# A change to a kernel

A Trainium2 kernel in raw Bass. Each change is traced through the code before it is run; then its result is given, and at the end why.

## The inputs

From the reference program:

~~~python
kernel_name = 'mk_conv_preact_d4_conv_nchw256_r4_1f32fe'
~~~

The reference program's inputs, by name, type and shape:

~~~text
x: float32 [16, 64, 16, 16]
L0_conv_pre_w: float32 [64, 64]
L0_conv_pre_b: float32 [64]
L0_conv_pre_gn_g: float32 [64]
L0_conv_pre_gn_b: float32 [64]
L0_conv_sp_w1: float32 [64, 16]
L0_conv_sp_b1: float32 [16]
L0_conv_sp_w2: float32 [16, 16]
L0_conv_sp_b2: float32 [16]
L0_conv_alpha_w: float32 [16, 24]
L0_conv_alpha_b: float32 [24]
L0_conv_mu_w: float32 [16, 24]
L0_conv_mu_b: float32 [24]
L0_conv_sigma_w: float32 [16, 24]
L0_conv_sigma_b: float32 [24]
L0_conv_mix_w: float32 [16, 24]
L0_conv_mix_b: float32 [24]
L0_conv_gate_w: float32 [16, 4]
L0_conv_gate_b: float32 [4]
L0_conv_post_w: float32 [64, 64]
L0_conv_post_b: float32 [64]
L0_conv_post_gn_g: float32 [64]
L0_conv_post_gn_b: float32 [64]
L1_conv_W_in: float32 [296, 64]
L1_conv_conv_w: float32 [160, 1, 3, 3]
L1_conv_conv_b: float32 [160]
L1_conv_dt_bias: float32 [8]
L1_conv_A_log: float32 [8]
L1_conv_D: float32 [8]
L1_conv_ln_g: float32 [128]
L1_conv_ln_b: float32 [128]
L1_conv_W_out: float32 [64, 128]
L2_conv_Wq: float32 [64, 64]
L2_conv_bq: float32 [64]
L2_conv_Wk: float32 [64, 64]
L2_conv_bk: float32 [64]
L2_conv_Wv: float32 [64, 64]
L2_conv_bv: float32 [64]
L2_conv_Wo: float32 [64, 64]
L2_conv_bo: float32 [64]
L3_conv_weight: float32 [64, 64, 3, 3]
L3_conv_bias: float32 [64]
L3_conv_off_w: float32 [18, 64, 3, 3]
L3_conv_off_b: float32 [18]
L3_conv_mask_w: float32 [9, 64, 3, 3]
L3_conv_mask_b: float32 [9]
~~~

## The kernel

This version passes the check below. Parts that the changes do not touch are left out, as marked.

~~~python
from contextlib import ExitStack
import numpy as np
import concourse.bass as bass
from concourse import mybir
F32 = mybir.dt.float32
BF16 = mybir.dt.bfloat16
ALU = mybir.AluOpType
ACT = mybir.ActivationFunctionType
AX = mybir.AxisListType
B, C, H, W = 16, 64, 16, 16
N = H * W
P = 128
NP = B // 2
# ... lines 14 to 17 left out
HP, WP = H + 2, W + 2
W3 = 3
NH2, HD2 = 8, 8
NQ = B // 4
def ds(start, size):
    return bass.ds(start, size)
class Memory:
    semaphores = None
    def __init__(self, nc, name):
        self.nc, self.name, self.ctx = nc, name, ExitStack()
# ... lines 28 to 32 left out
    def sb(self, name, shape, dt=F32):
        return self.ctx.enter_context(self.nc.sbuf_tensor(f"{self.name}_{name}", shape, dt))
    def ps(self, name, shape, dt=F32):
        return self.ctx.enter_context(self.nc.psum_tensor(f"{self.name}_{name}", shape, dt))
    def sem(self, name):
        return Memory.semaphores.enter_context(self.nc.semaphore(f"{self.name}_{name}"))
    def sems(self, names):
        return [self.sem(n) for n in names.split()]
class Steps:
    def __init__(self, eng, sem, n=0):
        self.eng, self.sem, self.n = eng, sem, n
    def __call__(self, ins):
        ins.then_inc(self.sem, 1)
        self.n += 1
        self.eng.wait_ge(self.sem, self.n)
    def free(self, ins):
        ins.then_inc(self.sem, 1)
        self.n += 1
    def settle(self):
        self.eng.wait_ge(self.sem, self.n)
class NormSignals:
    def __init__(self, mem):
        self.own, self.stats_ready, self.mean_ready, self.sp_ready, self.spread_ready, self.var_ready, self.sd_ready = (
            mem.sems("norm_own norm_stats norm_mean norm_sp norm_spread norm_var norm_sd"))
        self.norms = self.own_steps = 0
class GroupNorm:
# ... lines 59 to 61 left out
        self.turn = signals.norms
        self.avg, self.mean, self.spread = avg, mean, spread
        self.bn, self.mv = mem.sb(name + "_bn", [P, NP, 6]), mem.sb(name + "_mv", [P, NP, 2])
        self.d, self.sp, self.var, self.sd, self.scale, self.shift = (
            mem.sb(f"{name}_{n}", [P, NP]) for n in ("d", "sp", "var", "sd", "scale", "shift"))
    def vector(self, dve, source, bias=None, gamma=None, beta=None):
        on, turn = self.signals, self.turn
# ... lines 69 to 77 left out
        dve.sem_inc(on.stats_ready, 1)
        dve.wait_ge(on.mean_ready, turn)
# ... lines 80 to 82 left out
        dve.wait_ge(on.spread_ready, turn)
        dve.tensor_scalar(self.sp[:], self.spread, EPS, None, ALU.add).then_inc(on.var_ready, 1)
        dve.wait_ge(on.sd_ready, turn)
# ... lines 86 to 96 left out
    def tensor(self, pe):
        on, turn = self.signals, self.turn
        pe.wait_ge(on.stats_ready, turn)
        pe.matmul(self.mean, self.avg[:], self.mv[:, :, 0], start=True, stop=True).then_inc(on.mean_ready, 1)
        pe.wait_ge(on.sp_ready, turn)
        pe.matmul(self.spread, self.avg[:], self.var[:], start=True, stop=True).then_inc(on.spread_ready, 1)
    def scalar(self, act):
        on, turn = self.signals, self.turn
        act.wait_ge(on.var_ready, turn)
        act.activation(self.sd[:], self.sp[:], ACT.Sqrt).then_inc(on.sd_ready, 1)
def layer0(nc, ins, signals, x, x_in, avg2):
    with Memory(nc, "L0") as m:
# ... lines 109 to 124 left out
        (loaded, own, xn_ready, y1_ready, norm1_ready, z_ready, s1_ready, h1_ready, s2_ready, h2_ready, sel_ready,
         par_ready, exp_in, exp_out, coef_ready) = m.sems(
            "loaded own xn_ready y1_ready norm1_ready z_ready s1_ready h1_ready s2_ready h2_ready sel_ready "
            "par_ready exp_in exp_out coef_ready")
        (uu_ready, e_ready, poly_ready, t_ready, t_used, norm2_ready, out_ready, added) = m.sems(
# ... lines 130 to 133 left out
        with nc.Block() as block:
            @block.sync
            def _(sp):
                for dst, src in LOADS:
                    sp.dma_start(dst, ins[src]).then_inc(loaded, 16)
            @block.vector
            def _(dve):
# ... lines 141 to 154 left out
                dve.sem_inc(norm1_ready, 1)
# ... lines 156 to 160 left out
                step(dve.tensor_tensor(par[:], par_ps, b_par[:, :].unsqueeze(1).broadcast_to([P, NP, NPAR]), ALU.add))
                al, mu, sg, mx = (par[:, :, NB * k:NB * (k + 1)] for k in range(4))
                per_basis = lambda v: v[:, :].unsqueeze(2).broadcast_to([P, NP, NB])
# ... lines 164 to 167 left out
                dve.sem_inc(exp_in, 1)
# ... lines 169 to 180 left out
                dve.sem_inc(coef_ready, 1)
# ... lines 182 to 186 left out
                dve.sem_inc(t_ready, 2)
                with dve.Fori(0, NP // 2) as i:
                    for q in range(2):
                        k = 2 * i + q
                        dve.wait_ge(t_ready, k + 1)
                        for j in range(NB):
                            dve.tensor_scalar(poly[:, q, j, :], z[:, ds(k, 1), :], zc1[:, ds(k, 1), j], zc0[:, ds(k, 1), j],
# ... lines 194 to 202 left out
                dve.sem_inc(norm2_ready, 1)
# ... lines 204 to 208 left out
            def _(pe):
# ... lines 210 to 223 left out
                pe.sem_inc(t_used, 2)
                pe.wait_ge(coef_ready, 1)
                with pe.Fori(0, NP // 2) as i:
                    for q in range(2):
                        k = 2 * i + q
                        pe.matmul(y2[:, ds(k, 1), :], w_post[:], z[:, ds(k, 1), :], start=True, stop=False)
                        pe.wait_ge(t_ready, k + 3)
                        for j in range(NB):
                            mm = pe.matmul(y2[:, ds(k, 1), :], w_post[:], t[:, q, j:j + 1, :], start=False, stop=(j == NB - 1))
# ... lines 233 to 235 left out
            def _(act):
# ... lines 237 to 254 left out
                with act.Fori(0, NP // 2) as i:
                    for q in range(2):
                        k = 2 * i + q
                        act.wait_ge(t_ready, k + 1)
                        for j in range(NB):
                            act.activation(uu[:, q, j, :], z[:, ds(k, 1), :], ACT.Square, scale=inv[:, ds(k, 1), j],
                                           bias=minus_mu[:, ds(k, 1), j]).then_inc(uu_ready, 1)
# ... lines 262 to 268 left out
def pad_stack(nc, pool, edge_ready, xpad, stack):
    pool.memset(xpad[:], 0.0).then_inc(edge_ready, 1)
    pool.wait_ge(edge_ready, 1)
    pool.memset(stack[C:P, :, H * WP + WP:HP * WP], 0.0).then_inc(edge_ready, 1)
def send_stack(sp, xpad_ready, stack_in, xpad, stack):
    for g in range(NQ):
        sp.wait_ge(xpad_ready, 2 * g + 2)
        src = xpad[:, 2 * g:2 * g + 2, :]
        dst = stack[:, 4 * g:4 * g + 4, :].rearrange("p (n e) s -> p n e s", e=2)
        for e in range(2):
            sp.dma_start(dst[0:C, :, e, :], src[C * e:C * e + C]).then_inc(stack_in[g], 16)
            sp.dma_start(dst[C:P, :, e, 0:(HP - 1) * WP], src[C * e:C * e + C, :, WP:HP * WP]).then_inc(stack_in[g], 16)
def image(stack, b, n=1):
    return stack[:, ds(b, n), :].rearrange("p n (r c) -> p n r c", c=WP)
# ... lines 283 to 285 left out
def layer1(nc, ins, signals, x, avg2):
    with Memory(nc, "L1") as m:
        w_in, cw = m.sb("w_in", [P, DI + 32]), m.sb("cw", [P, 6, DI + 32])
        w_tap = m.sb("w_tap", [P, 6, DI + 32])
        w_z, w_dt, w_out, w_out2, w_cen = m.sb("w_z", [P, DI]), m.sb("w_dt", [P, 32]), m.sb("w_out", [P, C]), m.sb("w_out2", [P, P]), m.sb("w_cen", [P, C])
        w_g = m.sb("w_g", [P, C])
        ident, center, ones = m.sb("ident", [P, P]), m.sb("center", [P, P]), m.sb("ones", [P, C])
        quarter, vec = m.sb("quarter", [P, 4]), m.sb("vec", [P, 7])
        a_exp, b_out = m.sb("a_exp", [P, 1]), m.sb("b_out", [P, 1])
        xpad, stack = m.sb("xpad", [P, NP, HP * WP]), m.sb("stack", [P, B, HP * WP])
        dt, dt_e, da = m.sb("dt", [P, NQ, N]), m.sb("dt_e", [P, NQ, N]), m.sb("da", [P, NQ, N])
        xs, zs, bc = m.sb("xs", [P, 4, N]), m.sb("zs", [P, 4, N]), m.sb("bc", [P, NQ, N])
        b_t, bt_all, da_t, v = m.sb("b_t", [P, 2, 4, 32]), m.sb("bt_all", [P, NQ, 2, 4, DS1]), m.sb("da_t", [P, NQ, 2, 4, NH1]), m.sb("v", [P, 2, 4, DI])
# ... lines 299 to 305 left out
        (loaded, weights_in, own, edge_ready, xpad_ready, tap_ready, g_ready, cen_ps, cen_ready, dt_ps, dt_v, dt_exp, dt_ln, act_own, da_tps, bc_conv, bc_ready) = m.sems(
            "loaded weights_in own edge_ready xpad_ready tap_ready g_ready cen_ps cen_ready dt_ps dt_v dt_exp dt_ln act_own da_tps bc_conv bc_ready")
        stack_in = m.sems("stack_in0 stack_in1 stack_in2 stack_in3")
        (conv_ready, acts_ready, bt_ready, xt_ready, bt_copied, v_ready, kv_ps, kv_ready, y_ps, y_own, y_ready, cen_y, sq_ready, o_ready,
         var_ready, o_copied) = m.sems(
            "conv_ready acts_ready bt_ready xt_ready bt_copied v_ready kv_ps kv_ready y_ps y_own y_ready cen_y sq_ready o_ready var_ready o_copied")
        added, sd_ready, sd_in = m.sems("added sd_ready sd_in")
        LOADS = [(w_in[:], "w_in"), (w_z[:], "w_z"), (w_dt[:], "w_dt"), (w_out[:], "w_out"), (w_out2[:], "w_out2"),
                 (ident[:], "ident"), (center[:], "center"), (ones[:], "ones"), (quarter[:], "quarter"), (vec[:], "l1_vec")]
        LOADS += [(cw[C * e:C * e + C, 3 * k:3 * k + 3, :], ins["conv_w"][2 * k + e:2 * k + e + 1].broadcast_to([C, 3, DI + 32]))
                  for k, e in ((0, 0), (0, 1), (1, 0))]
        with nc.Block() as block:
            @block.sync
            def _(sp):
                for dst, src in LOADS:
                    sp.dma_start(dst, ins[src] if isinstance(src, str) else src).then_inc(loaded, 16)
# ... lines 322 to 324 left out
            def _(pool):
                pad_stack(nc, pool, edge_ready, xpad, stack)
                pool.wait_ge(edge_ready, 2)
                pool.memset(cw[C:P, 3:6, :], 0.0).then_inc(edge_ready, 1)
# ... lines 329 to 331 left out
            def _(dve):
                gn.vector(dve, lambda p: x[:, p, :])
                dve.wait_ge(edge_ready, 4)
                for p in range(NP):
                    dst = xpad[:, p, :].rearrange("p (r c) -> p r c", c=WP)[:, 1:1 + H, 1:1 + W]
                    dve.tensor_scalar(dst, x[:, p, :].rearrange("p (r c) -> p r c", c=W), gn.scale[:, p:p + 1], gn.shift[:, p:p + 1],
                                      ALU.mult, ALU.add).then_inc(xpad_ready, 1)
                dve.wait_ge(loaded, 16 * len(LOADS))
                dve.tensor_tensor(w_tap[:], cw[:], w_in[:, :].unsqueeze(1).broadcast_to([P, 6, DI + 32]), ALU.mult).then_inc(tap_ready, 1)
                dve.tensor_scalar(w_g[:], w_out[:], vec[:, 3:4], None, ALU.mult).then_inc(g_ready, 1)
                dve.wait_ge(cen_ps, 2)
                dve.tensor_copy(w_cen[:], k_ps[:, 0, 0:C]).then_inc(cen_ready, 1)
                dve.tensor_copy(b_out[:], k_ps[:, 0, C:C + 1]).then_inc(cen_ready, 1)
# ... lines 345 to 348 left out
                dve.sem_inc(dt_v, 1)
# ... lines 350 to 352 left out
                dve.sem_inc(dt_v, 1)
# ... lines 354 to 358 left out
                dve.sem_inc(y_ready, 2)
                dve.sem_inc(o_copied, 2)
                with dve.Fori(0, NQ) as q:
                    dve.tensor_copy(b_t[:, :, :, DS1:2 * DS1].rearrange("p h j k -> p (h j) k"),
                                    bt_all[:, ds(q, 1)].rearrange("p q h j k -> p (q h j) k")).then_inc(bt_copied, 1)
                    dve.wait_ge(xt_ready, q + 1)
                    for h in range(2):
                        dve.tensor_tensor(v[:, h].rearrange("p j (h d) -> p (j h) d", d=HD1),
                                          t_ps[:, h].rearrange("p j (h d) -> p (j h) d", d=HD1),
                                          da_t[:, ds(q, 1), h].rearrange("p q j h -> p (q j h)").unsqueeze(2).broadcast_to([P, 4 * NH1, HD1]),
                                          ALU.mult).then_inc(v_ready, 1)
                    dve.wait_ge(kv_ps, q + 1)
                    dve.tensor_tensor(kv[:], k_ps[:, 0, 0:DI].unsqueeze(1).broadcast_to([P, 4, DI]),
                                      quarter[:, :].unsqueeze(2).broadcast_to([P, 4, DI]), ALU.mult).then_inc(kv_ready, 1)
# ... lines 373 to 382 left out
                    dve.tensor_copy(o_all[:, ds(2 * q, 2), :], k_ps[:]).then_inc(o_copied, 1)
                    dve.wait_ge(var_ready, q + 1)
                    dve.tensor_copy(var_all[:, ds(2 * q, 2), :], t_y[:, 0:2, :]).then_inc(o_copied, 1)
                dve.wait_ge(o_copied, 2 * NQ + 2)
                for h in range(2):
                    r = slice(4 * h, 4 * h + 4)
                    step(dve.tensor_scalar(var_all[:, r, :], var_all[:, r, :], EPS, None, ALU.add))
                    dve.sem_inc(sd_in, 1)
                for h in range(2):
                    r = slice(4 * h, 4 * h + 4)
# ... lines 393 to 397 left out
            def _(act):
# ... lines 399 to 408 left out
                with act.Fori(0, NQ) as q:
# ... lines 410 to 415 left out
                for h in range(2):
                    r = slice(4 * h, 4 * h + 4)
# ... lines 418 to 420 left out
            def _(pe):
# ... lines 422 to 424 left out
                pe.matmul(k_ps[:, 0, 0:C], center[:], w_g[:], start=True, stop=True).then_inc(cen_ps, 1)
                pe.matmul(k_ps[:, 0, C:C + 1], w_out2[:], vec[:, 4:5], start=True, stop=True).then_inc(cen_ps, 1)
                for g in range(NQ):
# ... lines 428 to 449 left out
                def quad(q, more):
                    pe.wait_ge(o_copied, 2 * q + 2)
                    pe.wait_ge(acts_ready, 2 * q + 1)
                    for h in range(2):
                        for j in range(4):
                            mm = pe.transpose(t_ps[:, h, j, :], xs[:, j, h * P:(h + 1) * P], ident[:])
# ... lines 456 to 467 left out
                    for j in range(4):
                        mm = pe.matmul(t_y[:, j, :], kv[:, j, :], bc[:, ds(q, 1), :], start=True, stop=True)
# ... lines 470 to 477 left out
                    for j in range(4):
                        mm = pe.matmul(k_ps[C * (j % 2):C * (j % 2) + C, j // 2, :], w_cen[:], y[:, j, :], start=True, stop=True)
                    mm.then_inc(o_ready, 1)
                    pe.wait_ge(sq_ready, q + 1)
                    for j in range(4):
                        mm = pe.matmul(t_y[C * (j % 2):C * (j % 2) + C, j // 2, :], ones[:], sq[:, j, :], start=True, stop=True)
                    mm.then_inc(var_ready, 1)
                for g in range(NQ):
# ... lines 486 to 490 left out
                for g in range(NQ):
                    for h in range(2):
                        mm = pe.transpose(t_ps[:, g // 2, 2 * (g % 2) + h, :], da[:, g, h * P:(h + 1) * P], ident[:])
                mm.then_inc(da_tps, 1)
                pe.wait_ge(bc_ready, 1)
                for g in range(NQ):
                    for h in range(2):
                        mm = pe.transpose(z_ps[:, g, h * P:(h + 1) * P], bc[:, g, h * P:(h + 1) * P], ident[:])
                mm.then_inc(bt_ready, 1)
                pe.wait_ge(y_ready, 2)
                proj_z(0)
                with pe.Fori(0, NQ - 1) as q:
                    quad(q, True)
                quad(NQ - 1, False)
def layer2(nc, ins, signals, x, avg2):
    TOP = 48
    with Memory(nc, "L2") as m:
        w_q, w_k, w_v, ident = (m.sb(n, [P, P]) for n in ("w_q", "w_k", "w_v", "ident"))
        w_o, b_v, vec = m.sb("w_o", [P, 2, C]), m.sb("b_v", [P, P]), m.sb("vec", [P, 3])
# ... lines 510 to 516 stand in the diff
        ctx, ctx_r, ctx_n, ctx_c = m.sb("ctx", [P, 2, 2, N]), m.sb("ctx_r", [P, 16]), m.sb("ctx_n", [P, 2, 2, 4 * HD2]), m.sb("ctx_c", [P, P])
# ... lines 518 to 528 stand in the diff
            "ctx_copied o_ready o_added v_x_ready norm_own passed")
        LOADS = [(t[:], n) for t, n in ((w_q, "w_q"), (w_k, "w_k"), (w_v, "w_v"), (ident, "ident"), (w_o, "w_o"), (b_v, "b_v"), (vec, "l2_vec"))]
        with nc.Block() as block:
            @block.sync
            def _(sp):
# ... lines 534 to 579 stand in the diff
                        n = 2 * i + b
                        pool.wait_ge(ev_done, 2 * n + 2)
                        pool.tensor_copy(v_x[:, b, :, :, 0:HD2],
                                         v_all[:, ds(i, 1), :, b, :].rearrange("p i t (h d) -> p (i t) h d", d=HD2)).then_inc(v_x_ready, 1)
            @block.vector
            def _(dve):
                gn.vector(dve, lambda p: x[:, p, :])
                for p in range(NP):
                    dve.tensor_scalar(xn[:, p, :], x[:, p, :], gn.scale[:, p:p + 1], gn.shift[:, p:p + 1],
                                      ALU.mult, ALU.add).then_inc(xn_ready, 1)
                step = Steps(dve, own)
                for g in range(NQ):
                    for s in range(2):
                        dve.wait_ge(hi_ready, 2 * g + s + 1)
                        step(dve.tensor_tensor(rest[:, s], full[:, s], parts[:, g, s, 0], ALU.subtract))
                        step(dve.tensor_copy(parts[:, g, s, 1], rest[:, s]))
                        dve.tensor_tensor(parts[:, g, s, 2], rest[:, s], parts[:, g, s, 1], ALU.subtract).then_inc(parts_ready, 1)
                for h in range(2):
                    dve.wait_ge(v_ps_ready, h + 1)
                    dve.tensor_tensor(v_all[:, 4 * h:4 * h + 4].rearrange("p n t e c -> p (n t) (e c)"),
                                      ring[:, 2 * h:2 * h + 2].rearrange("p a (t c) -> p (a t) c", c=P),
                                      b_v[:, :].unsqueeze(1).broadcast_to([P, 8, P]), ALU.add).then_inc(v_all_ready, 1)
                dve.sem_inc(max_read, 2)
                dve.sem_inc(o_added, 1)
                def largest(n, b, k):
                    if k == 0:
                        dve.wait_ge(mx_turned, n + 1)
                    dve.wait_ge(max_ps, 8 * n + k + 1)
                    head = 4 * (k % 2) + k // 2
                    dve.tensor_reduce(mx[:, b, :, head], ring[:, k % 2].rearrange("p (q s) -> p q s", q=2), AX.X, ALU.max).then_inc(max_read, 1)
                def split_max(n, b):
                    dve.wait_ge(mx_turned, n + 3)
                    dve.wait_ge(m_stacked, 64 * n + 64)
                    dve.tensor_scalar(m_parts[:, b, 0], m_ps[0:8, 0:N], -1.0, None, ALU.mult).then_inc(m_ready, 1)
                    dve.wait_ge(m_ready, 2 * n + 1)
                    dve.scalar_tensor_tensor(out=m_parts[:, b, 1], in0=m_ps[0:8, 0:N], scalar=-1.0, in1=m_parts[:, b, 0],
                                             op0=ALU.mult, op1=ALU.subtract).then_inc(m_ready, 1)
                def normalize(n):
                    dve.wait_ge(ctx_turned, n + 3)
                    cols = a_ps[:, :].rearrange("p (g q j k) -> p (g q) j k", g=2, q=2, j=4)
                    dve.reciprocal(ctx_r[:].rearrange("p (a j) -> p a j", j=4), cols[:, :, :, HD2]).then_inc(norm_own, 1)
                    dve.wait_ge(norm_own, n + 1)
                    for q in range(2):
                        ins_ = dve.tensor_tensor(ctx_n[:, q].rearrange("p g (j d) -> p g j d", d=HD2), cols[:, q::2, :, 0:HD2],
                                                 ctx_r[:].rearrange("p (g q j) -> p g q j", g=2, q=2)[:, :, q, :].unsqueeze(3).broadcast_to([P, 2, 4, HD2]),
                                                 ALU.mult).then_inc(ctx_normed, 1)
                def take_back(n):
                    dve.wait_ge(ctx_back, n + 1)
                    dve.tensor_copy(ctx_c[:], a_ps[:, 0:P]).then_inc(ctx_copied, 1)
                def add(n, i, b):
                    half = slice(C * b, C * b + C)
# ... lines 631 to 638 stand in the diff
                        if k == 1 and S:
                            split_max(n - 1, 1 - b)
                        if k == 3 and D:
                            normalize(n - 3)
                        if k == 5 and D:
                            take_back(n - 3)
                        if k == 7 and D:
                            add(n - 3, i - 2 + b, 1 - b)
                turns(dve, turn)
            @block.scalar
            def _(act):
                gn.scalar(act)
                act.wait_ge(loaded, 16 * len(LOADS))
                for g in range(NQ):
                    for s, src, ready in ((0, ring[:, g], q_ps_ready), (1, k_bank(g), k_ps_ready)):
                        act.wait_ge(ready, g + 1)
                        if g:
                            act.wait_ge(parts_ready, 2 * g)
                        act.activation(full[:, s], src, ACT.Identity, bias=vec[:, s:s + 1]).then_inc(full_ready, 1)
                        act.wait_ge(full_ready, 2 * g + s + 1)
# ... lines 659 to 666 stand in the diff
                            act.wait_ge(s_ready, 8 * c + k + 1)
                            if k in (0, 4):
                                act.wait_ge(ev_done, 2 * c + 3 + k // 4)
                            act.activation(e[:, k], ring[:, 2 + k % 2], ACT.Exp, scale=HD2 ** -0.5).then_inc(e_ready, 1)
                        if k == 1 and D:
                            act.wait_ge(ev_done, 2 * (c - 1) + 6)
                            act.wait_ge(ctx_turned, c)
                            act.activation(ctx[:, 1 - b], ctx_ps[:, 1 - b], ACT.Copy).then_inc(ctx_ready, 1)
                turns(act, turn, lag=2)
            @block.tensor
            def _(pe):
                gn.tensor(pe)
                pe.wait_ge(loaded, 16 * len(LOADS))
                for g in range(NQ):
                    pe.wait_ge(xn_ready, 2 * g + 2)
                    if g == 0:
                        pe.wait_ge(xn_ready, NP)
                    pe.matmul(ring[:, g], w_q[:], xn[:, 2 * g:2 * g + 2, :], start=True, stop=True).then_inc(q_ps_ready, 1)
                    pe.matmul(k_bank(g), w_k[:], xn[:, 2 * g:2 * g + 2, :], start=True, stop=True).then_inc(k_ps_ready, 1)
                for h in range(2):
                    pe.wait_ge(hi_ready, 4 * h + 4)
                    for p in range(4 * h, 4 * h + 4):
                        for t in range(2):
                            mm = pe.matmul(ring[:, p // 2, (2 * (p % 2) + t) * P:(2 * (p % 2) + t + 1) * P], xn[:, p, t * P:(t + 1) * P], w_v[:],
                                           start=True, stop=True)
                    mm.then_inc(v_ps_ready, 1)
                pe.sem_inc(mx_turned, 2)
                pe.sem_inc(ev_done, 4)
# ... lines 695 to 714 stand in the diff
                    pe.wait_ge(v_x_ready, c + 1)
                    pe.wait_ge(ctx_ready, c + 1)
                    for t in range(2):
                        for j in range(4):
# ... lines 719 to 734 stand in the diff
                                mm = pe.transpose(m_ps[0:8, q * P:(q + 1) * P], mx[:, 1 - b, q, :], ident[:])
                            mm.then_inc(mx_turned, 1)
                        if k == 1 and D:
                            context(n - 3, 1 - b, 1)
# ... lines 739 to 752 stand in the diff
                            half = slice(C * (1 - b), C * (1 - b) + C)
# ... lines 754 to 773 stand in the diff
    TW = 2 * KK * C // 3
    CH = 4
    THIRD = TN // 3
    with Memory(nc, "L3") as m:
        w_off, w_all = m.sb("w_off", [P, 6, 32]), m.sb("w_all", [P, 2 * KK * C])
        sel_f, sel = m.sb("sel_f", [P, 3, P]), m.sb("sel", [P, 3, P], BF16)
        grid, w_grid, vec = m.sb("grid", [P, N]), m.sb("w_grid", [P, 32]), m.sb("vec", [P, 3])
        xpad, stack = m.sb("xpad", [P, NP, HP * WP]), m.sb("stack", [P, B, HP * WP])
        off, sig = m.sb("off", [P, NQ, N]), m.sb("sig", [P, NQ, N])
        hat, mask = m.sb("hat", [P, TN]), m.sb("mask", [C, TN])
        rest, parts = m.sb("rest", [P, 2, THIRD]), m.sb("parts", [P, 3, TN], BF16)
        hats = m.sb("hats", [P, 2, 2, TN], BF16)
        xn, t_sb = m.sb("xn", [P, 2, N]), m.sb("t_sb", [P, 2, 2, 2 * KK * C])
        cols, s = m.sb("cols", [P, 2, 2 * N]), m.sb("s", [P, 2, 2, 2 * N])
        row_ps, col_ps, acc = m.ps("row_ps", [P, 2, 2, 2 * N]), m.ps("col_ps", [P, 2, 2 * N]), m.ps("acc", [P, 2, 2 * N])
        off_ps = lambda g: row_ps[:, g // 2, g % 2, 0:N]
        gn = GroupNorm(m, signals, "gn", avg2, acc[:, 0, 0:NP], acc[:, 1, 0:NP])
        off_dram = nc.dram_tensor("L3_offsets", (B, 3 * KK, N), F32, kind="Internal").ap()
        hat_dram = nc.dram_tensor("L3_hat_parts", (B // CH, 2, CH, H, 3, TN), BF16, kind="Internal").ap()
        (loaded, edge_ready, xpad_ready, sel_ready, off_conv, off_ready, off_stored, dist_ready, hat_ready, masked, hi_ready,
         rest_ready, mid_ready, parts_ready, hats_stored, hat_in) = m.sems(
            "loaded edge_ready xpad_ready sel_ready off_conv off_ready off_stored dist_ready hat_ready masked hi_ready "
            "rest_ready mid_ready parts_ready hats_stored hat_in")
        stack_in = m.sems("stack_in0 stack_in1 stack_in2 stack_in3")
        (hats_in, xn_ready, row_ready, col_ready, col_read, s_ready, s_used, added, passed) = m.sems(
            "hats_in xn_ready row_ready col_ready col_read s_ready s_used added passed")
        LOADS = [(w_off[:], "w_off"), (w_all[:], "w_all"), (sel_f[:], "sel"), (grid[:], "grid"), (w_grid[:], "w_grid"),
                 (vec[:], "l3_vec")]
        def hat_split(eng):
            def weigh_hat(c, j):
                cut = slice(THIRD * j, THIRD * j + THIRD)
                eng.wait_ge(hat_ready, 3 * c + j + 1)
                eng.tensor_tensor(hat[0:C, cut], hat[0:C, cut], mask[:, cut], ALU.mult).then_inc(masked, 1)
            def take_rest(c, j):
                cut = slice(THIRD * j, THIRD * j + THIRD)
                if not isinstance(c, int) or 3 * c + j > 1:
                    eng.wait_ge(parts_ready, 3 * c + j - 1)
                eng.wait_ge(hi_ready, 3 * c + j + 1)
                eng.tensor_tensor(rest[:, j % 2], hat[:, cut], parts[:, 0, cut], ALU.subtract).then_inc(rest_ready, 1)
            def take_last(c, j):
                cut = slice(THIRD * j, THIRD * j + THIRD)
                eng.wait_ge(mid_ready, 3 * c + j + 1)
                eng.tensor_tensor(parts[:, 2, cut], rest[:, j % 2], parts[:, 1, cut], ALU.subtract).then_inc(parts_ready, 1)
            return ((weigh_hat, 0), (weigh_hat, 1), (take_rest, 0), (weigh_hat, 2), (take_rest, 1), (take_last, 0),
                    (take_rest, 2), (take_last, 1), (take_last, 2))
        with nc.Block() as block:
            @block.sync
            def _(sp):
                for dst, src in LOADS:
                    sp.dma_start(dst, ins[src] if isinstance(src, str) else src).then_inc(loaded, 16)
                sp.wait_ge(edge_ready, 2)
                send_stack(sp, xpad_ready, stack_in, xpad, stack)
                def store_offsets(quads):
                    for j in range(4):
                        dst = off_dram.rearrange("(g j) r n -> j r g n", j=4)[j]
                        sp.dma_start(dst[0:2 * KK, quads], off[32 * j:32 * j + 2 * KK, quads]).then_inc(off_stored, 16)
                        sp.dma_start(dst[2 * KK:, quads], sig[32 * j + 2 * KK:32 * j + 3 * KK, quads]).then_inc(off_stored, 16)
                def load_positions(c):
                    four = off_dram[ds(CH * c, CH)]
                    for k in range(2):
                        src = four[:, KK * k:KK * k + KK].rearrange("u r n -> u (r n)").unsqueeze(1).broadcast_to([CH, H, TN])
                        sp.dma_start(hat[C * k:C * k + C, :], src).then_inc(hat_in, 16)
                    sp.dma_start(mask[:], four[:, 2 * KK:].rearrange("u r n -> u (r n)").unsqueeze(1).broadcast_to([CH, H, TN])).then_inc(hat_in, 16)
                def store_hats(c):
                    for j in range(3):
                        cut = slice(THIRD * j, THIRD * j + THIRD)
                        sp.wait_ge(parts_ready, 3 * c + j + 1)
                        sp.sem_inc(passed, 1)
                        sp.dma_start(hat_dram[ds(c, 1), :, :, :, :, cut].rearrange("c k u y t n -> (c k u y) t n"),
                                     parts[:, :, cut]).then_inc(hats_stored, 16)
                    sp.wait_ge(hats_stored, 48 * c + 48)
                    sp.sem_inc(passed, 1)
                def load_hats(n, c, b):
                    for k in range(2):
                        src = hat_dram[ds(c, 1), k, 2 * b:2 * b + 2].rearrange("c e y t n -> (c y t) e n")
                        sp.dma_start(hats[64 * k:64 * k + 3 * H, b], src).then_inc(hats_in, 16)
                    sp.wait_ge(hats_in, 32 * n + 32)
                    sp.sem_inc(passed, 1)
                def next_chunk(i, more):
                    store_hats(i + 1)
                    for b in range(2):
                        sp.wait_ge(s_used, KK * (2 * i + b) + 11)
                        sp.sem_inc(passed, 1)
# ... lines 857 to 860 left out
                store_offsets(slice(0, 1))
                sp.wait_ge(off_stored, 128)
                load_positions(0)
                sp.wait_ge(off_ready, 2 * NQ)
                store_offsets(slice(1, NQ))
# ... lines 866 to 871 left out
                with sp.Fori(0, B // CH - 2) as i:
                    next_chunk(i, True)
                next_chunk(B // CH - 2, False)
            @block.gpsimd
            def _(pool):
# ... lines 877 to 879 left out
                with pool.Fori(1, B // CH) as c:
# ... lines 881 to 883 left out
            def _(dve):
                gn.vector(dve, lambda p: x[:, p, :])
                dve.wait_ge(edge_ready, 2)
                for p in range(NP):
                    dst = xpad[:, p, :].rearrange("p (r c) -> p r c", c=WP)[:, 1:1 + H, 1:1 + W]
                    dve.tensor_scalar(dst, x[:, p, :].rearrange("p (r c) -> p r c", c=W), gn.scale[:, p:p + 1], gn.shift[:, p:p + 1],
# ... lines 890 to 892 left out
                def norm(n, b):
                    dve.tensor_scalar(xn[:, b, :], x[:, ds(n, 1), :], gn.scale[:, ds(n, 1)], gn.shift[:, ds(n, 1)], ALU.mult, ALU.add).then_inc(xn_ready, 1)
# ... lines 895 to 898 left out
                dve.sem_inc(s_ready, 2)
                dve.sem_inc(added, 2)
                def sample(n, b, t, c):
# ... lines 902 to 905 left out
                    dve.tensor_tensor(s[:, q], row_ps[:, q], cols[:, q:q + 1].broadcast_to([P, 2, 2 * N]), ALU.mult).then_inc(s_ready, 1)
                def pair(n, b, more, _):
# ... lines 908 to 915 left out
                    dve.scalar_tensor_tensor(out=x[:, ds(n, 1), :], in0=acc[:, b, 0:N], scalar=vec[:, 2:3], in1=x[:, ds(n, 1), :],
# ... lines 917 to 920 left out
            def _(act):
                gn.scalar(act)
                act.wait_ge(loaded, 16 * len(LOADS))
                for g in range(NQ):
# ... lines 925 to 927 left out
                def make_hat(c, j):
                    cut = slice(THIRD * j, THIRD * j + THIRD)
# ... lines 930 to 933 left out
                def take_first(c, j):
                    cut = slice(THIRD * j, THIRD * j + THIRD)
                    act.wait_ge(masked, 3 * c + j + 1)
                    if not isinstance(c, int) or c > 0:
                        act.wait_ge(hats_stored, 48 * c)
                    act.activation(parts[:, 0, cut], hat[:, cut], ACT.Copy).then_inc(hi_ready, 1)
                def take_second(c, j):
                    cut = slice(THIRD * j, THIRD * j + THIRD)
                    act.wait_ge(rest_ready, 3 * c + j + 1)
                    act.activation(parts[:, 1, cut], rest[:, j % 2], ACT.Copy).then_inc(mid_ready, 1)
# ... lines 944 to 947 left out
                def take_t(b, c, k, r):
                    act.wait_ge(col_ready, c + 1)
                    act.activation(t_sb[:, b, k // 3, ds(k % 3 * TW, TW)], col_ps[:, r, 0:TW], ACT.Copy).then_inc(col_read, 1)
# ... lines 951 to 973 left out
            def _(pe):
                gn.tensor(pe)
                pe.wait_ge(loaded, 16 * len(LOADS))
                for g in range(NQ):
# ... lines 978 to 984 left out
                pe.sem_inc(s_used, 2)
                def weigh(b, c, k, r):
                    if not isinstance(c, int) or c > 1:
# ... lines 988 to 999 left out
                def samples(n, b, t):
# ... lines 1001 to 1005 left out
                    for h in range(2):
                        for e in range(2):
                            mm = pe.matmul(acc[C * e:C * e + C, b, 0:N], t_sb[:, b, h, (KK * e + t) * C:(KK * e + t + 1) * C],
# ... lines 1009 to 1013 left out
                pe.wait_ge(off_ready, 2 * NQ)
# ... lines 1015 to 1034 left out
def pairs(eng, pair):
    with eng.Fori(0, NP // 2 - 1) as i:
# ... lines 1037 to 1040 left out
def program(nc, ins, out, layers=4):
    Memory.semaphores = ExitStack()
    with Memory.semaphores, Memory(nc, "all") as m:
        x, avg2 = m.sb("x", [P, NP, N]), m.sb("avg2", [P, P])
        x_in, x_out = m.sems("x_in x_out")
# ... lines 1046 to 1068 left out
def lay_out(a):
    f = np.float32
    part = np.arange(P)
    t = {"x": a["x"]}
    t["avg2"] = (part[:, None] // 2 == part[None, :] // 2).astype(f) / f(2)
    t["avg8"] = (part[:, None] // 8 == part[None, :] // 8).astype(f) / f(8)
# ... lines 1075 to 1081 left out
    group_k, parity_k = part // 32, part // 16 % 2
    group_c, parity_c = part % C // 16, part // C
# ... lines 1084 to 1089 left out
    none = np.zeros((C, DI), f)
# ... lines 1091 to 1094 left out
    t["ident"] = np.eye(P, dtype=f)
    t["center"] = np.eye(P, dtype=f) - f(1 / DI)
    t["ones"] = np.full((P, C), 1 / DI, f)
    t["quarter"] = (part[:, None] // 32 == np.arange(4)).astype(f)
# ... lines 1099 to 1103 left out
    order = np.arange(C).reshape(4, 2, HD2).transpose(1, 2, 0).reshape(C)
    t["w_q"], t["w_k"], t["w_v"] = two_blocks(a["L2_conv_Wq"][order].T), two_blocks(a["L2_conv_Wk"][order].T), two_blocks(a["L2_conv_Wv"].T)
    t["w_o"] = two_blocks(a["L2_conv_Wo"].T).reshape(P, 2, C)
# ... lines 1107 to 1109 left out
    w_off = np.zeros((2, C, 2, W3, 32), f)
# ... lines 1111 to 1113 left out
    t["w_all"] = two_blocks(a["L3_conv_weight"].transpose(1, 2, 3, 0).reshape(C, -1))
    bias = np.concatenate([a["L3_conv_off_b"][0::2], a["L3_conv_off_b"][1::2], a["L3_conv_mask_b"]])
    t["l3_vec"] = np.stack([np.tile(np.pad(bias, (0, 32 - 27)), 4), -(part % H).astype(f), np.tile(a["L3_conv_bias"], 2)], 1)
    k, r = np.divmod(part, 3)
    col = part[None, :]
    rows = [(part[:, None] < 48) & (k[:, None] == 8 * h + col // W) for h in range(2)]
    k = (part - 64) // 3
    t["sel"] = np.stack(rows + [(part[:, None] >= 64) & (part[:, None] < 112) & (k[:, None] == col % W)], 1).astype(f)
# ... lines 1122 to 1129 left out
def kernel(**inputs):
# ... lines 1131 to 1134 left out
    for name, a in lay_out({k: np.asarray(v) for k, v in inputs.items()}).items():
        a = np.ascontiguousarray(a)
        arrays[f"in_{name}"] = a
        ins[name] = nc.dram_tensor(f"in_{name}", a.shape, mybir.dt.from_np(a.dtype), kind="ExternalInput").ap()
# ... lines 1139 to 1142 left out
~~~

## The check

Each version is built for the chip and then run in the instruction-level simulator with its race detector on. The run must end, and the outputs must be finite and agree with the reference within bounds. A version can fail by a data race, a semaphore race, a deadlock, NaN or inf, wrong values, a read of memory that it has not written, or a refusal by the build. The simulator fills memory that was never written with NaN and refuses most reads of bytes that still belong to an earlier tile.

## Change 1, to the kernel above

~~~diff
--- before.py
+++ after.py
@@ -510,7 +510,7 @@
         xn = m.sb("xn", [P, NP, N])
         full, rest = m.sb("full", [P, 2, 2 * N]), m.sb("rest", [P, 2, 2 * N])
         parts = m.sb("parts", [P, 4, 2, 3, 2 * N], BF16)
-        k_st, q_st = m.sb("k_st", [P, 4, B, N], BF16), m.sb("q_st", [P, 2, 4, B, N], BF16)
+        k_st, q_st = m.sb("k_st", [P, NQ, 4, 2, 2, N], BF16), m.sb("q_st", [P, 2, NQ, 4, 2, 2, N], BF16)
         v_all, v_x = m.sb("v_all", [P, NP, 2, 2, C]), m.sb("v_x", [P, 2, 2, NH2, 32])
         e = m.sb("e", [P, 8, 2 * N])
         mx, m_parts = m.sb("mx", [P, 2, 2, 8]), m.sb("m_parts", [8, 2, 2, N], BF16)
@@ -518,11 +518,11 @@
         ring, ctx_ps, a_ps, m_ps = m.ps("ring", [P, 4, 2 * N]), m.ps("ctx_ps", [P, 2, 2 * N]), m.ps("a_ps", [P, 2 * N]), m.ps("m_ps", [P, 2 * N])
         k_bank = lambda g: [ctx_ps[:, 0], ctx_ps[:, 1], a_ps[:], m_ps[:]][g]
         gn = GroupNorm(m, signals, "gn", avg2, a_ps[:, 0:NP], m_ps[:, 0:NP])
-        scratch = [nc.dram_tensor(f"L2_{n}_parts", (2, 3, HD2, 4, B, N), BF16, kind="Internal").ap() for n in "qk"]
+        scratch = [nc.dram_tensor(f"L2_{n}_parts", (NQ, 3, 2, HD2, 4, 2, 2 * N), BF16, kind="Internal").ap() for n in "qk"]
         (loaded, own, filled, xn_ready, q_ps_ready, k_ps_ready, full_ready, hi_ready, parts_ready, v_ps_ready, v_all_ready,
          pool_own) = m.sems("loaded own filled xn_ready q_ps_ready k_ps_ready full_ready hi_ready parts_ready v_ps_ready v_all_ready pool_own")
         stored = m.sems("stored0 stored1 stored2 stored3")
-        stacked = m.sems("stacked0 stacked1 stacked2 stacked3")
+        stacked = m.sem("stacked")
         (max_ps, max_read, mx_turned, m_ready, m_stacked, s_ready, e_ready, ev_done, ctx_ready, ctx_turned, ctx_normed, ctx_back,
          ctx_copied, o_ready, o_added, v_x_ready, norm_own, passed) = m.sems(
             "max_ps max_read mx_turned m_ready m_stacked s_ready e_ready ev_done ctx_ready ctx_turned ctx_normed ctx_back "
@@ -534,46 +534,55 @@
                 for dst, src in LOADS:
                     sp.dma_start(dst, ins[src]).then_inc(loaded, 16)
                 sp.sem_inc(m_stacked, 128)
-                sp.wait_ge(filled, 4)
+                def store_parts(g):
+                    for s in range(2):
+                        sp.wait_ge(parts_ready, 2 * g + s + 1)
+                        for b in range(2):
+                            dst = scratch[s][g].rearrange("t e d p b n -> b (e d p) t n")[b]
+                            sp.dma_start(dst, parts[C * b:C * b + C, g, s]).then_inc(stored[g], 16)
+                def load_stacks(g, h):
+                    for slot, part, count in ((0, 0, 3), (3, 1, 2), (5, 2, 1)):
+                        rows = slice(64 * h + HD2 * slot, 64 * h + HD2 * (slot + count))
+                        src = scratch[0][g, part, h].rearrange("d p b n -> d (p b n)").unsqueeze(0).broadcast_to([count, HD2, 4 * 4 * N])
+                        sp.dma_start(q_st[rows, h, g].rearrange("r p b n s -> r (p b n s)"), src).then_inc(stacked, 16)
+                        src = scratch[1][g, 0:count, h].rearrange("t d p b n -> t d (p b n)")
+                        sp.dma_start(k_st[rows, g].rearrange("r p b n s -> r (p b n s)"), src).then_inc(stacked, 16)
+                def send_maxima(i, j):
+                    n, b = 4 * i + j, j % 2
+                    sp.wait_ge(m_ready, 2 * n + 2)
+                    sp.sem_inc(passed, 1)
+                    for h in range(2):
+                        for t in range(2):
+                            dst = q_st[64 * h + TOP + t:64 * h + TOP + t + 1, h, ds(i, 1), :, b, j // 2, :].rearrange("t i p s -> t (i p) s")
+                            sp.dma_start(dst, m_parts[4 * h:4 * h + 4, b, t, :]).then_inc(m_stacked, 16)
+                    sp.wait_ge(m_stacked, 64 * n + 192)
+                    sp.sem_inc(passed, 1)
+                store_parts(0)
+                store_parts(1)
                 for g in range(NQ):
-                    sp.wait_ge(parts_ready, 2 * g + 2)
-                    two = slice(2 * g, 2 * g + 2)
-                    for s in range(2):
-                        for b in range(2):
-                            for h in range(2):
-                                dst = scratch[s].rearrange("e t d h (b n) s -> b e (d h) t n s", b=2)[b, h, :, :, two]
-                                src = parts[C * b + 32 * h:C * b + 32 * h + 32, g, s].rearrange("p t (n s) -> p t n s", n=2)
-                                sp.dma_start(dst, src).then_inc(stored[g], 16)
-                    sp.wait_ge(stored[g], 128)
-                    for h in range(2):
-                        for s, pieces in ((0, [(slot, part, 1) for slot, part in enumerate((0, 0, 0, 1, 1, 2))]),
-                                          (1, [(0, 0, 3), (3, 0, 2), (5, 0, 1)])):
-                            for slot, part, count in pieces:
-                                rows = slice(64 * h + HD2 * slot, 64 * h + HD2 * (slot + count))
-                                dst = (q_st[rows, h] if s == 0 else k_st[rows]).rearrange("r h (b n) s -> r (h b) n s", b=2)[:, :, two]
-                                src = scratch[s][h, part:part + count].rearrange("t d h (b n) s -> (t d) (h b) n s", b=2)[:, :, two]
-                                sp.dma_start(dst, src).then_inc(stacked[g], 16)
-                with sp.Fori(0, NP) as i:
-                    for b in range(2):
-                        n = 2 * i + b
-                        sp.wait_ge(m_ready, 2 * n + 2)
-                        sp.sem_inc(passed, 1)
-                        for h in range(2):
-                            for t in range(2):
-                                dst = q_st[64 * h + TOP + t:64 * h + TOP + t + 1, h, :, ds(NP * b + i, 1), :]
-                                sp.dma_start(dst, m_parts[4 * h:4 * h + 4, b, t, :]).then_inc(m_stacked, 16)
-                        sp.wait_ge(m_stacked, 64 * n + 192)
-                        sp.sem_inc(passed, 1)
+                    sp.wait_ge(stored[g], 64)
+                    sp.wait_ge(filled, 2 * g + 2)
+                    if g:
+                        sp.wait_ge(stacked, 12 * 16 * g)
+                    for h in range(2):
+                        load_stacks(g, h)
+                        if h == 0 and g + 2 < NQ:
+                            store_parts(g + 2)
+                        if 2 <= 2 * g + h < 6:
+                            send_maxima(0, 2 * g + h - 2)
+                with sp.Fori(1, NQ) as i:
+                    for j in range(4):
+                        send_maxima(i, j)
             @block.gpsimd
             def _(pool):
-                pool.memset(q_st[:], 0.0).then_inc(filled, 1)
-                pool.wait_ge(filled, 1)
-                for h in range(2):
-                    pool.memset(k_st[64 * h + 32:64 * h + 64], 1.0).then_inc(filled, 1)
-                    pool.wait_ge(filled, 2 + h)
+                for g in range(NQ):
+                    pool.memset(q_st[:, :, g].bitcast(F32) if False else q_st[:, :, g], 0.0).then_inc(filled, 1)
+                    pool.memset(k_st[:, g], 1.0).then_inc(filled, 1)
+                pool.wait_ge(filled, 2 * NQ)
                 pool.memset(v_x[:], 0.0).then_inc(pool_own, 1)
                 pool.wait_ge(pool_own, 1)
-                pool.memset(v_x[:, :, :, :, HD2:HD2 + 1], 1.0).then_inc(filled, 1)
+                pool.memset(v_x[:, :, :, :, HD2:HD2 + 1], 1.0).then_inc(pool_own, 1)
+                pool.wait_ge(pool_own, 2)
                 pool.wait_ge(v_all_ready, 2)
                 with pool.Fori(0, NP) as i:
                     for b in range(2):
@@ -631,8 +640,8 @@
                     dve.wait_ge(o_ready, n + 1)
                     dve.scalar_tensor_tensor(out=x[half, ds(i, 1), :], in0=a_ps[half, N:2 * N], scalar=vec[half, 2:3], in1=x[half, ds(i, 1), :],
                                              op0=ALU.add, op1=ALU.add).then_inc(o_added, 1)
-                def turn(i, b, A, S, D):
-                    n = 2 * i + b
+                def turn(g, j, A, S, D):
+                    n, i, b = 4 * g + j, 2 * g + j // 2, j % 2
                     for k in range(8):
                         if A:
                             largest(n, b, k)
@@ -659,8 +668,8 @@
                         act.activation(parts[:, g, s, 0], src, ACT.Identity, bias=vec[:, s:s + 1]).then_inc(hi_ready, 1)
                 act.sem_inc(e_ready, 2)
                 act.sem_inc(ctx_ready, 2)
-                def turn(i, b, A, S, D):
-                    n = 2 * i + b
+                def turn(g, j, A, S, D):
+                    n, b = 4 * g + j, j % 2
                     c = n - 2
                     for k in range(8):
                         if A:
@@ -695,20 +704,21 @@
                 pe.sem_inc(ctx_turned, 2)
                 pe.wait_ge(v_all_ready, 2)
                 pe.wait_ge(hi_ready, 2 * NQ)
-                pe.wait_ge(stacked[0], 18 * 16)
                 def largest(n, k, at):
                     h, p = k % 2, k // 2
+                    g, j = at
                     pe.wait_ge(max_read, 8 * n + k + 1)
                     for q in range(2):
-                        mm = pe.matmul(ring[:, k % 2, q * N:(q + 1) * N], q_st[:, h, p, ds(at, 1), q * P:(q + 1) * P], k_st[:, p, ds(at, 1), :],
+                        mm = pe.matmul(ring[:, k % 2, q * N:(q + 1) * N], q_st[:, h, ds(g, 1), p, j % 2, j // 2, q * P:(q + 1) * P], k_st[:, ds(g, 1), p, j % 2, j // 2, :],
                                        start=True, stop=True)
                     mm.then_inc(max_ps, 1)
                 def scores(c, k, at):
                     p, t = k // 2, k % 2
+                    g, j = at
                     if k == 0:
                         pe.wait_ge(m_stacked, 64 * c + 192)
                     pe.wait_ge(e_ready, 8 * c + k + 1)
-                    pe.matmul(ring[:, 2 + k % 2], k_st[:, p, ds(at, 1), t * P:(t + 1) * P], q_st[:, :, p, ds(at, 1), :],
+                    pe.matmul(ring[:, 2 + k % 2], k_st[:, ds(g, 1), p, j % 2, j // 2, t * P:(t + 1) * P], q_st[:, :, ds(g, 1), p, j % 2, j // 2, :],
                               start=True, stop=True).then_inc(s_ready, 1)
                 def context(c, b, g):
                     pe.wait_ge(e_ready, 8 * c + 4 * g + 6)
@@ -719,16 +729,18 @@
                             mm = pe.matmul(ctx_ps[32 * j:32 * j + 32, b, g * N:(g + 1) * N], v_x[:, b, t, 4 * g + j, :],
                                            e[:, 4 * g + 2 * (j // 2) + t, (j % 2) * N:(j % 2 + 1) * N], start=(t == 0), stop=(t == 1))
                     mm.then_inc(ev_done, 1)
-                def turn(i, b, A, S, D):
-                    n = 2 * i + b
-                    C_ = not isinstance(i, int) or 2 <= n < B + 2
+                def turn(g, j, A, S, D):
+                    n, b = 4 * g + j, j % 2
+                    if j == 0 and A:
+                        pe.wait_ge(stacked, 12 * 16 * (g + 1))
+                    scored = not isinstance(g, int) or 2 <= n < B + 2
                     for k in range(8):
                         if A:
-                            largest(n, k, NP * b + i)
-                        if C_:
-                            scores(n - 2, k, NP * b + i - 1)
+                            largest(n, k, (g, j))
+                        if scored:
+                            scores(n - 2, k, (g, j - 2) if j >= 2 else (g - 1, j + 2))
                         if k == 0 and S:
-                            if not isinstance(i, int) or n > 1:
+                            if not isinstance(g, int) or n > 1:
                                 pe.wait_ge(m_ready, 2 * n - 2)
                             pe.wait_ge(max_read, 8 * n + 2)
                             for q in range(2):
@@ -739,14 +751,14 @@
                         if k == 2 and D:
                             pe.wait_ge(ctx_ready, n)
                             pe.wait_ge(o_added, n - 2)
-                            for g in range(2):
+                            for four in range(2):
                                 for q in range(2):
-                                    mm = pe.transpose(a_ps[:, (2 * g + q) * P:(2 * g + q + 1) * P], ctx[:, 1 - b, g, q * P:(q + 1) * P], ident[:])
+                                    mm = pe.transpose(a_ps[:, (2 * four + q) * P:(2 * four + q + 1) * P], ctx[:, 1 - b, four, q * P:(q + 1) * P], ident[:])
                             mm.then_inc(ctx_turned, 1)
                         if k == 4 and D:
                             pe.wait_ge(ctx_normed, 2 * (n - 3) + 2)
                             pe.transpose(a_ps[:, 0:P], ctx_n[:].rearrange("p q g c -> p (q g c)"), ident[:]).then_inc(ctx_back, 1)
-                        if k == 5 and C_:
+                        if k == 5 and scored:
                             context(n - 2, b, 0)
                         if k == 6 and D:
                             pe.wait_ge(ctx_copied, n - 2)
@@ -754,20 +766,15 @@
                             for q in range(2):
                                 mm = pe.matmul(a_ps[half, N + q * P:N + (q + 1) * P], w_o[:, q, :], ctx_c[:], start=True, stop=True)
                             mm.then_inc(o_ready, 1)
-                    if isinstance(n, int) and n == 3:
-                        for g in range(1, NQ):
-                            pe.wait_ge(stacked[g], 18 * 16)
                 turns(pe, turn)
 def turns(eng, turn, lag=0):
     for n in range(4):
-        enter = n < B if lag == 0 else n >= lag
-        turn(n // 2, n % 2, enter, n >= 1, n >= 3)
-    with eng.Fori(2, NP) as i:
-        for b in range(2):
-            turn(i, b, True, True, True)
-    for n in range(B, B + 3):
-        enter = False if lag == 0 else n < B + lag
-        turn(n // 2, n % 2, enter, n == B, True)
+        turn(0, n, n >= lag, n >= 1, n >= 3)
+    with eng.Fori(1, NQ) as g:
+        for j in range(4):
+            turn(g, j, True, True, True)
+    for j in range(3):
+        turn(NQ, j, j < lag, j == 0, True)
 def layer3(nc, ins, signals, x, avg2):
     KK = 9
     TN = KK * N
~~~

### Trace

1. Hunks in order.
 - `k_st` and `q_st` become g-major: `[P,NQ,4,2,2,N]` and `[P,2,NQ,4,2,2,N]`.
 - `scratch` becomes `(NQ,3,2,HD2,4,2,2N)`, and `stacked` becomes one semaphore.
 - SP is rewritten as `store_parts`, `load_stacks` and `send_maxima`, interleaved.
 - Pool memsets run per g, and the last `v_x` memset moves from `filled` to `pool_own`.
 - The DVE, ACT and PE `turn` functions take `(g, j)`. PE waits on `stacked` at `j == 0`. The loop variable `four` replaces an inner `g`, and `scored` replaces `C_`.
 - `turns` loops g from 1 to 3 with four turns each.

2. Space. `k_st` held 4*16*256 = 16384 elements and now holds 4*4*2*2*256 = 16384. `q_st` stays at 32768. `scratch` is 4*3*2*8*4*2*512 = 786432 against 2*3*8*4*16*256 = 786432. Nothing grows.

3. Does the stored layout match the channel order? `order` lists channels as (e, d, p), and `rearrange("t e d p b n -> b (e d p) t n")[b]` gives [64,3,512] with the strides of e, d and p nesting as 32768, 4096 and 1024. The source `parts[C*b:C*b+C, g, s]` is [64,3,512]. Its 512 columns are pairs 2g and 2g+1, since PE formed them from `xn[:, 2*g:2*g+2, :]`. The values match.

4. Load shapes. For q with count 3, the destination rows 64h to 64h+23 are viewed as [24,4096], and the source is [8,4096] broadcast to [3,8,4096]. The inner order p, b, (n s) equals `q_st[row,h,g]` as p b n s. Slots 0-2 take part 0, slots 3-4 part 1, slot 5 part 2. For k, `scratch[1][g,0:count,h]` gives parts 0,1,2 then 0,1 then 0, as the removed lists did. Are unequal ranks accepted? `load_positions` in layer 3 copies a [4,16,TN] source into `hat[C*k:C*k+C, :]`, so unequal ranks alone are not refused by this builder.

5. Fill values. k rows 0..47 of each half are overwritten by loads, and rows 48..63 keep 1.0. q rows 48 and 49 are zero until the maxima arrive, and the opposite half stays zero. That equals the old content. The memset must precede the loads: `sp.wait_ge(filled, 2*g+2)`, and Pool increments twice per g, q then k. At g=3 the wait is 8 and eight increments exist. `v_x` ones are now closed by `pool.wait_ge(pool_own, 2)` before the copies, and PE reads `v_x` behind `v_x_ready`.

6. Is the Pool operand legal? `.bitcast(F32) if False else ...` selects the plain slice. `q_st[:, :, g]` has free dims [2,4,2,2,256]. The last four are contiguous, so it reduces to [2,4096] with a step of 16384 elements, under the 32768 that the Trainium skill says overflows the step field. The instruction format there has a 4-D layout, so five free dims need merging in the builder. The passing code printed has memsets with four free dims (`v_x[:]`, old `q_st[:]`) but none with five. This stays a small open risk, without a line showing refusal.

7. `stored` and `stacked` counts. `store_parts(g)` issues 2*2 = 4 DMAs, 64 increments, matching `wait_ge(stored[g], 64)`. `load_stacks` issues 6 per h, 12 per g, so 192. Could completions of g+1 satisfy a wait meant for g? SP executes `wait_ge(stacked, 192*g)` before any load of g, so group g+1 starts only after all of g landed. PE's 192*(g+1) therefore means groups 0..g are complete. `parts_ready` 2g+s+1 counts the DVE writes of part 2, which follow the stepped part 1 and ACT's part 0 through `hi_ready`.

8. Can SP deadlock? Its order is: stores 0 and 1; loads 0 with store 2 between the halves; loads (1,0), store 3, maxima 0; loads (1,1), maxima 1; loads (2,0), maxima 2; loads (2,1), maxima 3; loads 3; then the loop.
 - Maxima 0 needs `m_ready` 2, set by `split_max(0)` in DVE turn 1. PE turns 0 and 1 need only `stacked` 192 and `hi_ready` 8; neither awaits maxima.
 - Maxima 1 needs PE turn 2, whose `scores(0)` waits `m_stacked` 192 = 128+64, given by maxima 0.
 - Maxima 2 needs turn 3, whose `scores(1)` waits 256, given by maxima 1.
 - Maxima 3 needs turn 4, where PE waits `stacked` 384. Loads of group 1 were issued earlier and `scores(2)` waits 320, given by maxima 2.
 - Turn 8 needs 576 and turn 12 needs 768. Loads 3 precede the SP loop, so neither depends on later maxima.
 The chain has no cycle.

9. Maxima addressing. For n = 4i+j the destination is `[row,h,i,:,j%2,j//2,:]`, four heads by 256. `(i p)` merges because stride 4096 = 4*1024. The source `m_parts[4h:4h+4,b,t]` matches the head index `4*(k%2)+k//2`. Rows 48 and 49 are disjoint from the load rows. Each send ends with `wait_ge(m_stacked, 64*n+192)`, so sends do not overlap; `split_max` waiting 64n+64 still covers reuse of `m_parts[b]`.

10. Turn indices. n=5: g=1, j=1, so pair 2 and b=1, and `scores(3)` uses (0,3), which is pair 1, b=1. n=6 uses (1,0), image 4. Tail n=16: (3,2), n=17: (3,3), n=18 not scored since 18 < 18 fails. DVE `add(n-3, i-2+b, 1-b)` at n=18: i=9, b=0, pair 7, b=1, image 15. Entry flags: ACT enters at n=2..17, and DVE and PE at 0..15; S is true for 1..16. All equal the old schedule.

11. Name shadowing. In PE `turn`, an inner `for g` would have made g an int for `scored` and for later loads; `four` avoids that. `largest`, `scores` and `context` bind their own g. The ACT turn shows no remaining use of `i`, and DVE defines it.

12. Removed waits. PE's `stacked[0]` wait is replaced in turn 0, and the waits on groups 1..3 by turns 4, 8 and 12. Ring bank 0 is still guarded by `v_all_ready` 2 and `max_read`. SP's `filled` 4 is replaced per group.

13. Weighing: ordering, counts and layout all close. The riskiest new access is PE's read of `q_st` group g while SP fills g+1; it is closed by `pe.wait_ge(stacked, 12 * 16 * (g + 1))` together with SP's own `stacked` wait. The residual doubt is the five-free-dim memset at build. The forecast is a pass.

Verdict before the run: it passes the check (chance of passing: 80 in 100).

### Result

The version passed the check.

## Why change 1 passed

A near version deadlocked:

~~~text
DeadlockException: Deadlock detected!
simulate(): machine quiescent with 6 timeline(s) still parked — deadlock:
  Core 0: SP waits for DVE, DVE waits for PE, PE waits for SP.
  The program has branches, so an instruction said to be still to come may never run.
  Core 0: SP is stuck at I-1439 (EventSemaphore, just before kernel.py:557): L2_m_ready (Sem195) is 6 and must be >= 8. DVE I-1908 (TensorScalarPtr, kernel.py:620) would add 1, but comes 5 instructions after I-1893, where DVE is stuck; 9 more instructions would add to it.
[cut]
~~~

From that version to this one (the hunks that bear on the fault; 3 others are left out):

~~~diff
--- before.py
+++ after.py
@@ -563,9 +563,11 @@
                     sp.wait_ge(stored[g], 64)
                     sp.wait_ge(filled, 2 * g + 2)
+                    if g:
+                        sp.wait_ge(stacked, 12 * 16 * g)
                     for h in range(2):
                         load_stacks(g, h)
                         if h == 0 and g + 2 < NQ:
                             store_parts(g + 2)
-                        if g > 0 and 2 * g + h < 6:
+                        if 2 <= 2 * g + h < 6:
                             send_maxima(0, 2 * g + h - 2)
                 with sp.Fori(1, NQ) as i:
@@ -731,4 +732,6 @@
                 def turn(g, j, A, S, D):
                     n, b = 4 * g + j, j % 2
+                    if j == 0 and A:
+                        pe.wait_ge(stacked, 12 * 16 * (g + 1))
                     scored = not isinstance(g, int) or 2 <= n < B + 2
                     for k in range(8):
@@ -764,7 +767,4 @@
                                 mm = pe.matmul(a_ps[half, N + q * P:N + (q + 1) * P], w_o[:, q, :], ctx_c[:], start=True, stop=True)
                             mm.then_inc(o_ready, 1)
-                    if isinstance(n, int) and n == 3:
-                        for g in range(1, NQ):
-                            pe.wait_ge(stacked[g], 12 * 16)
                 turns(pe, turn)
 def turns(eng, turn, lag=0):
~~~

The place most likely to break is the cycle SP to DVE to PE around the first four turns. SP runs `send_maxima(0, 3)` after `load_stacks(2, 1)` and before any load of group 3. That call waits for `m_ready` 2*3+2 = 8, and the last two increments come from `split_max(3)`, which DVE runs in turn 4.

In the near version PE, at the end of turn 3, waited on `stacked[g]` for g = 1, 2 and 3. SP would issue the group 3 loads only after those maxima. The message fits: SP is stuck with `L2_m_ready` at 6, needing 8, and DVE is parked five instructions before the increment at I-1908, while PE waits for SP. The cut message does not print PE's wait; it is likely `stacked[3]`.

The passing version drops that block. PE's `pe.wait_ge(stacked, 12 * 16 * (g + 1))` asks at turn 4 for only 384, groups 0 and 1, both issued before `send_maxima(0, 1)`. The 768 is asked at turn 12.

One semaphore is sound because SP's `sp.wait_ge(stacked, 12 * 16 * g)` lets no load of group g start before 192*g is reached. The near version lacks that line but keeps one semaphore per group; no version with the single semaphore and without the line is shown. The change from `g > 0 and` to `2 <=` alters nothing. The deciding rule, that no engine may wait on work its supplier queues behind a wait that needs that engine's later turns, comes from the code and the message.

On a chip. No chip run of this version is shown, and a pass in the simulator leaves that open.

The trace in hindsight. The forecast was right. Step 8 decided it: its SP order and the values 384, 320, 576 and 768 recount correctly and close the cycle that the near version hit, and step 7 justifies the single semaphore. Step 8 is false in "PE turns 0 and 1 need only `stacked` 192 and `hi_ready` 8": `largest` also waits `max_read` 8*n+k+1, and `v_all_ready` 2 precedes the turns; neither depends on the maxima. Step 11 is false in saying that an inner `for g` would have changed `scored`: `scored` is set before the `k` loop, so only the later `(g, j)` arguments to `largest` and `scores` would have been wrong. Step 13 ranked the read of `q_st` during the next fill as riskiest and left out the deadlock, which was the nearer danger. The pass settles step 6's doubt about the five-free-dimension memset for this build, and step 4's doubt about unequal ranks. Step 6 had rested on how the builder merges dimensions.

To carry over. When loads on one queue are interleaved with sends that wait on their consumer, list the queue's order and check, at each consumer wait, that everything counted was queued ahead of any send needing that consumer's later turns.
